# A change to a kernel

A Trainium2 kernel in raw Bass. Each change is traced through the code before it is run; then its result is given, and at the end why.

## The inputs

From the reference program:

~~~python
kernel_name = 'mk_adj_preln_d2_adj_256_422be1'
~~~

The reference program's inputs, by name, type and shape:

~~~text
x: float32 [64, 256, 256]
adj: float32 [64, 256, 256]
L0_gnn_W: float32 [256, 256]
L0_gnn_b: float32 [256]
L1_gnn_w_se: float32 [3, 256]
L1_gnn_b_se: float32 [3]
L1_gnn_conv1_w: float32 [256, 256, 1]
L1_gnn_bn1_g: float32 [256]
L1_gnn_bn1_b: float32 [256]
L1_gnn_bn1_m: float32 [256]
L1_gnn_bn1_v: float32 [256]
L1_gnn_conv2_w: float32 [256, 256, 17]
L1_gnn_bn2_g: float32 [256]
L1_gnn_bn2_b: float32 [256]
L1_gnn_bn2_m: float32 [256]
L1_gnn_bn2_v: float32 [256]
L1_gnn_w_msg: float32 [256, 256]
L1_gnn_b_msg: float32 [256]
L1_gnn_w_ih: float32 [768, 512]
L1_gnn_b_ih: float32 [768]
L1_gnn_w_hh: float32 [768, 256]
L1_gnn_b_hh: float32 [768]
~~~

## The kernel

This version passes the check below. Parts that the changes do not touch are left out, as marked.

~~~python
import math
from contextlib import ExitStack
import numpy as np
import concourse.bass as bass
from concourse import mybir
F32 = mybir.dt.float32
F32R = mybir.dt.float32r
ACT = mybir.ActivationFunctionType
ALU = mybir.AluOpType
AX_X = mybir.AxisListType.X
NT = 80
NF = NT // 2
# ... lines 13 to 46 left out
class Place:
    def __init__(self, nc, at):
        self.nc, self.at = nc, at
    def __call__(self, name, shape, dt=F32):
        t = self.nc.alloc_sbuf_tensor_at(name, shape, dt, offset=self.at)
        self.at += -(-4 * math.prod(shape[1:]) // 32) * 32
# ... lines 53 to 58 left out
    def wait_ge(self, sem, v):
        if v > self.past.get(sem.name, 0):
            self.past[sem.name] = v
            self.e.wait_ge(sem, v)
def mm3(lhs, rhs, o, first, last, pairs):
    n = 3 * len(pairs)
    i = 0
    for l, r in pairs:
        for a, c in ((0, 0), (0, 1), (1, 0)):
            yield lhs[a][l], rhs[c][r], o, first and i == 0, last and i == n - 1
            i += 1
def multiply(e, steps):
    for l, r, o, start, stop in steps:
        done = e.matmul(o, l, r, start=start, stop=stop, skip_group_check=True)
    return done
NAMES = """
# ... lines 75 to 81 stand in the diff
idf xct xchi xclo ghn gr gin gz gn tr v w nn tz dl e oo lx20 lx21 ot osb so0 so1
""".split()
def gnn_kernel(nc, x, adj, adjt, w0t, w1mt, wset, wgt, w2r, bc, cols, ftab, gtab, ttab, eye, out):
    NB = x.shape[0]
    NP, NG = NB // 2, NB // 4
    NW = -(-256 // 7)
    UNITS = 2 * -(-NW // 3)
    blocked = "(p n) (j i) (h q k) -> p h q i n j k"
# ... lines 90 to 96 stand in the diff
    with ExitStack() as ctx:
        S = {n: ctx.enter_context(nc.semaphore(n)) for n in NAMES}
        P = [ctx.enter_context(nc.psum_tensor(f"P{i}", [128, 512], F32)) for i in range(8)]
        keep = Place(nc, -(-nc.sbuf_base // 64) * 64)
        ident = keep("ident", [128, 128])
        col = keep("col", [128, 32])
        cold = keep("cold", [128, 24])
        gt = keep("gt", [128, GT_COLUMNS])
        bse, low_u, low_v = col[:, 28:29], col[:, 29:30], col[:, 30:31]
        b2, hrz, hn_b, n_b = cold[:, 6:8], cold[:, 8:12], cold[:, 12:14], col[:, 20:22]
        tt_w = keep("tt_w", [119, 567])
        third = Place(nc, keep.at)
        taps = keep("taps", [119, NW, 256])
        wg = third.hl("wg", [128, 6, 768])
        third = Place(nc, keep.at)
        wf = [keep("wf0", [128, 20, 2, 256])]
        raw_wg = [third(f"st_wg{c}", [128, 768]) for c in range(6)]
        xnf = [third(f"xnf{i}", [128, 2, 512]) for i in range(2)]
        nms = [third(f"nms{i}", [128, 2, 256]) for i in range(2)]
        xnx = [third.hl("xnx0", [128, 2, 512])]
        p1, p2, p3 = Place(nc, keep.at), Place(nc, keep.at), Place(nc, keep.at)
        ft = p1("ft", [128, 2 * NT])
        hd = [p1(f"hd{i}", [128, 2, 256]) for i in range(2)]
        ah = [p1(f"ah{i}", [128, 512]) for i in range(2)]
        w0 = p1.hl("w0", [128, 2, 256])
        w1m = p1.hl("w1m", [128, 2, 512])
        p1.at += 32
        wse = p1.hl("wse", [128, 2, 128])
        b0 = p1("b0", [128, 256])
        b1m = p1("b1m", [128, 512])
        half = p1("half", [128, 4])
        guard = p1("guard", [128, 4])
        s2t = p1("s2t", [119, NW])
        sm = [p1(f"sm{i}", [128, 64]) for i in range(7)]
        xx = p1.hl("xx", [128, 512])
        p1.at += 32
        ag = p1.hl("ag", [128, 512])
        xn = p1("xn", [128, 2, 2, 128])
        xt = [p1("xt0", [128, 512])]
        p1.at = spectra_at = keep.at + 40960
# ... lines 137 to 143 stand in the diff
        st_w0 = stage("st_w0", [128, 2, 256])
        st_w1 = stage("st_w1", [128, 2, 512])
        st_se = stage("st_se", [128, 2, 128])
        ones = stage("ones", [128, 128])
        diag = stage("diag", [128, 6, 128])
# ... lines 149 to 155 stand in the diff
        uv = p1("uv", [128, 2, 256], F32R)
        tcm = p1("tcm", [128, 2, 512])
        h1 = [p1(f"h1{i}", [128, 2, 256]) for i in range(2)]
        af = p1("af", [128, 512])
        xst = [p1(f"xst{i}", [128, 2, NT, 16]) for i in range(2)]
        xt.append(p1("xt1", [128, 512]))
        xnb = p1("xnb", [128, 4, 4, 32])
# ... lines 163 to 169 stand in the diff
        mt = [p2(f"mt{i}", [128, 256]) for i in range(2)]
        yo = [p2(f"yo{i}", [128, 512]) for i in range(4)]
        xnx.append(p3.hl("xnx1", [128, 2, 512]))
        yt = [p3(f"yt{i}", [128, 5, 128]) for i in range(4)]
        nmx = [p3.hl(f"nmx{i}", [128, 2, 512]) for i in range(2)]
        xct = [p3(f"xct{i}", [128, 2, 256]) for i in range(2)]
        xcx = [p3.hl(f"xcx{i}", [128, 2, 2, 256]) for i in range(2)]
        oo = [p3(f"oo{i}", [128, 2, 2, 256]) for i in range(2)]
        tr = p3("tr", [128, 512])
        tz = p3("tz", [128, 512])
        gn = p3("gn", [128, 512])
        nn = p3("nn", [128, 512])
# ... lines 182 to 192 stand in the diff
            return min(7, 256 - 7 * b)
        def live(i, lag, n=NB):
            return 0 <= i - lag < n
        def load_x(e, b):
            e.wait_ge(S["st0"], b - 1)
            e.wait_ge(S["x2"], b - 4)
            e.e.dma_start(xs[b % 5][:, :, :], x[b]).then_inc(S[f"ldx{b % 2}"], 16)
        def load_adj(e, b):
            e.wait_ge(S["deg0"], b - 1)
# ... lines 202 to 249 stand in the diff
                e.wait_ge(S["taps"], j - 1)
                e.e.dma_start(taps[0:n, j, :], w2r[119 * j:119 * j + n]).then_inc(S[f"tap{j % 2}"], 16)
        def spectrum_out(e, b, c):
            g, j = b // 4, b % 4
            src = P[(DFT, OUT0)[c]][:, 0:4 * NT].rearrange("p (j r) -> p r j", j=4)
            dst = xst[g % 2][:, c, :, 4 * j:4 * j + 4]
            e.wait_ge(S[f"dft{c}"], b + 1)
            for half in "ab":
                e.wait_ge(S[f"sx{half}{g % 2}"], 32 * (g // 2))
            e.e.copy(dst, src).then_inc(S[f"xe{c}"], 1)
        def message_hi(e, b):
            e.wait_ge(S["tcm0"], b + 1)
            e.wait_ge(S["tcm1"], b + 1)
            e.wait_ge(S["nmp"], b)
            e.e.activation(ms[0][:, :, :], tcm[:, :, 256:512], ACT.Relu).then_inc(S["mshi"], 1)
        def relu(e, b):
            e.wait_ge(S["tcm0"], b + 1)
            e.wait_ge(S["tcm1"], b + 1)
# ... lines 268 to 280 stand in the diff
                e.e.copy(xx[0][:, :], xt[b % 2][:, :]).then_inc(S["xxhi"], 1)
            if live(i, 4):
                b = i - 4
                m = sm[b % 7]
                e.wait_ge(S["n1b"], b + 1)
                e.wait_ge(S["xnb"], b)
                for n in range(2):
# ... lines 288 to 297 stand in the diff
            if live(i, 2):
                b = i - 2
# ... lines 300 to 312 stand in the diff
                e.wait_ge(S["ones"], 4)
                e.e.activation(uvf[0:32, :, :], P[SXN][0:32, 0:256].unsqueeze(1).broadcast_to((32, 2, 256)),
                               ACT.Identity, bias=bse[0:32, :])
# ... lines 316 to 331 stand in the diff
                b = i - 1
                m = sm[b % 7]
                e.wait_ge(S["sbias"], b + 1)
                e.wait_ge(S["agg"], b - 1)
                for n in range(2):
                    t = e.e.activation(hd[b % 2][:, n, :], xs[b % 5][:, n, :], ACT.Relu,
                                       bias=m[:, 34 + n:35 + n], scale=m[:, 32 + n:33 + n])
                t.then_inc(S["hd"], 1)
        def norm(e, m, base, done):
            st = m[:, base:base + 12].rearrange("p (t s) -> p t s", t=2)
            mv = m[:, base + 12:base + 16].rearrange("p (t s) -> p t s", t=2)
            for i in range(2):
                t = e.e.bn_aggr(mv[:, i, :], st[:, i, :])
            t.then_inc(done, 1)
        def agg_low(e, b):
            e.wait_ge(S["aghi"], b + 1)
# ... lines 348 to 355 stand in the diff
                e.wait_ge(S["normrow"], 2)
                e.wait_ge(S["bm_in"], 16)
                e.e.tensor_tensor(tcm[:, 0, :], P[CM0][:, :], b1m[:, :], ALU.add).then_inc(S["tcm0"], 1)
            for n in UNITS_BEHIND.get(i - 1, ()):
                unit_out(e, n)
            if live(i, 1):
                b = i - 1
# ... lines 363 to 371 stand in the diff
                    t = e.e.scalar_tensor_tensor(out=uv[0:96, k, :], in0=uvh[0:96, k, :], scalar=low[0:96, :],
                                                 in1=uvf[0:96, k, :], op0=ALU.mult, op1=ALU.add)
                t.then_inc(S["uv"], 1)
            for n in UNITS_INSIDE.get(i, ()):
                unit_out(e, n)
            if i == 2:
                agg_low(e, 0)
                e.wait_ge(S["chi"], 1)
                e.e.tensor_tensor(w0[1][:, :, :], st_w0[:, :, :], w0[0][:, :, :], ALU.subtract).then_inc(S["clo"], 1)
            if live(i, 3):
                b = i - 3
                m = sm[b % 7]
                e.wait_ge(S["out0"], b + 1)
                e.wait_ge(S["dd"], b + 1)
                e.wait_ge(S[f"sx2{b % 2}"], 16 * (b // 2))
                e.wait_ge(S["xn"], b - 1)
                e.wait_ge(S["b0_in"], 16)
                for n in range(2):
                    t = e.e.scalar_tensor_tensor(
                        out=x2[b % 2][:, n, :], in0=P[OUT0][:, n * 256:n * 256 + 256], scalar=m[:, 30 + n:31 + n],
                        in1=b0[:, :], op0=ALU.mult, op1=ALU.add)
                t.then_inc(S["u"], 1)
                o = x2[b % 2]
                e.wait_ge(S["u"], b + 1)
# ... lines 396 to 410 stand in the diff
                                         op0=ALU.max, op1=ALU.subtract).then_inc(S["mslo"], 1)
# ... lines 412 to 419 stand in the diff
                b = i - 3
                st = sm[b % 7][:, 40:52].rearrange("p (t s) -> p t s", t=2)
                e.wait_ge(S["x2"], b + 1)
                for n in range(2):
                    t = e.e.bn_stats(st[:, n, :], x2[b % 2][:, n, :])
                t.then_inc(S["st1"], 1)
            if live(i, 3, NB - 1):
                agg_low(e, i - 2)
            if live(i, 3):
                b = i - 3
                e.wait_ge(S["st1"], b + 1)
                norm(e, sm[b % 7], 40, S["ag1"])
            if live(i, 0):
                b = i
                m = sm[b % 7]
                st = m[:, 0:12].rearrange("p (t s) -> p t s", t=2)
                e.wait_ge(S[f"ldx{b % 2}"], loaded(b, 2))
                e.wait_ge(S["hd"], b - 6)
                e.wait_ge(S["u"], b - 6)
                e.wait_ge(S["xn"], b - 6)
                for n in range(2):
                    t = e.e.bn_stats(st[:, n, :], xs[b % 5][:, n, :])
                t.then_inc(S["st0"], 1)
                e.wait_ge(S[f"lda{b % 2}"], loaded(b, 2))
                e.e.tensor_reduce(m[:, 22:24], a_[b % 2][:, :, :], AX_X, ALU.add).then_inc(S["deg0"], 1)
                e.wait_ge(S["deg0"], i + 1)
                e.e.tensor_scalar(m[:, 24:26], m[:, 22:24], -1.0, None, ALU.is_gt)
# ... lines 447 to 454 stand in the diff
                e.e.tensor_tensor(tcm[:, 1, :], P[CM1][:, :], b1m[:, :], ALU.add).then_inc(S["tcm1"], 1)
        def moments(e, m, base, done):
            mv = m[:, base + 12:base + 16].rearrange("p (t s) -> p s t", t=2)
            e.e.tensor_tensor(m[:, base + 16:base + 18], guard[:, 0:2], mv[:, 0, :], ALU.subtract)
            e.e.tensor_tensor(m[:, base + 18:base + 20], guard[:, 2:4], mv[:, 1, :], ALU.add).then_inc(done, 1)
        def first_gpsimd(e, i):
            if live(i, 4):
                b = i - 4
                m = sm[b % 7]
                e.wait_ge(S["ag1"], b + 1)
                moments(e, m, 40, S["ag1a"])
                e.wait_ge(S["ag1a"], b + 1)
                e.e.tensor_tensor(m[:, 36:38], m[:, 58:60], half[:, 0:2], ALU.pow).then_inc(S["rs1"], 1)
                e.wait_ge(S["rs1"], b + 1)
                e.e.tensor_tensor(m[:, 38:40], m[:, 56:58], m[:, 36:38], ALU.mult).then_inc(S["n1b"], 1)
            if live(i, 1):
# ... lines 471 to 475 left out
                e.wait_ge(S["degm"], b + 1)
                e.e.tensor_tensor(m[:, 26:30], m[:, 18:22], half[:, 0:4], ALU.pow).then_inc(S["rs0"], 1)
                e.wait_ge(S["rs0"], b + 1)
                e.e.tensor_tensor(m[:, 30:32], m[:, 28:30], m[:, 24:26], ALU.mult).then_inc(S["dd"], 1)
                e.wait_ge(S["dd"], b + 1)
                e.e.tensor_tensor(m[:, 32:34], m[:, 26:28], m[:, 30:32], ALU.mult).then_inc(S["sd"], 1)
                e.wait_ge(S["sd"], b + 1)
                e.e.tensor_tensor(m[:, 34:36], m[:, 16:18], m[:, 32:34], ALU.mult).then_inc(S["sbias"], 1)
            if live(i, 10, NW):
                j = i - 10
                e.wait_ge(S[f"tap{j % 2}"], loaded(j, 2))
                e.wait_ge(S["s2t"], 2)
# ... lines 488 to 498 stand in the diff
        def first_tensor(e, i):
            if live(i, 3):
                b = i - 3
                e.wait_ge(S["aghi"], b + 1)
                e.wait_ge(S["aglo"], b + 1)
                e.wait_ge(S["u"], b)
                e.wait_ge(S["xe1"], b - 4)
                e.wait_ge(S["clo"], 1)
                for n in range(2):
                    t = multiply(e.e, mm3([{f: h[:, f * 256 + n * 128:f * 256 + n * 128 + 128] for f in range(2)}
                                           for h in ag],
# ... lines 510 to 517 stand in the diff
                e.wait_ge(S["axlo"], b + 1)
                e.wait_ge(S["nm"], b)
                for d in range(2):
                    t = multiply(e.e, mm3([{m: h[:, m, d * 128:d * 128 + 128] for m in range(2)} for h in ms],
                                          [{m: h[:, m * 256:m * 256 + 256] for m in range(2)} for h in ax],
                                          P[NMP][:, d * 256:d * 256 + 256], True, True, [(0, 0), (1, 1)]))
                t.then_inc(S["nmp"], 1)
            for n in UNITS_INSIDE.get(i, ()):
                filter_unit(e, n)
            if live(i, 2):
                b = i - 2
                e.wait_ge(S["hd"], b + 1)
                e.wait_ge(S["ah"], b + 1)
                e.wait_ge(S["aglo"], b)
                for f in range(2):
                    for m in range(2):
                        t = e.e.matmul(P[AG][:, f * 256:f * 256 + 256], hd[b % 2][:, m, f * 128:f * 128 + 128],
# ... lines 535 to 550 stand in the diff
                e.wait_ge(S["clo"], 3)
# ... lines 552 to 571 stand in the diff
                                       for h in xx],
                                      [{c: h[:, c, :] for c in range(2)} for h in w1m],
                                      P[k][:, :], True, True, [(0, 0), (1, 1)])).then_inc(S[name], 1)
            for n in UNITS_BEHIND.get(i, ()):
                filter_unit(e, n)
        def unit_parts(n):
            m = n % UNITS
# ... lines 579 to 586 stand in the diff
            e.wait_ge(S["wevd"], min(n, EARLY))
            e.wait_ge(S["wev"], n - EARLY)
        def filter_unit(e, n):
            part = n // UNITS
            c, j0, turns = unit_parts(n)
            k = unit_bank(n)
            e.wait_ge(S["taps"], NW)
            e.wait_ge(S["tt_in"], 16)
            if n < ONE_BANK:
                e.wait_ge(S["aglo"], NB)
                e.wait_ge(S["wevd"], n)
            else:
                for name in ("aglo", "uvf", "xxlo", "tcm0", "tcm1"):
                    e.wait_ge(S[name], NB)
# ... lines 601 to 637 left out
        def load_first_spectra(e):
            for name in ("x2", "hd", "deg0", "ah"):
                e.wait_ge(S[name], NB)
# ... lines 641 to 660 left out
        def spectra_sum(e, f):
# ... lines 662 to 664 left out
            e.e.tensor_tensor(xsum[f % 3][:, :, :].rearrange("p c (g t) -> p (c g) t", g=16), x[:, 0], x[:, 1],
                              ALU.add).then_inc(S["xsum"], 1)
# ... lines 667 to 680 left out
        def weights_sum(e, f):
# ... lines 682 to 686 left out
            e.e.scalar_tensor_tensor(out=wsum[f % 3][:, :, :], in0=first, scalar=-1.0, in1=w[:, 1, :, :],
                                     op0=ALU.mult, op1=ALU.subtract).then_inc(S["wsum"], 1)
# ... lines 689 to 749 left out
        def freq_out(e, f, chunk):
# ... lines 751 to 757 left out
            e.e.tensor_tensor(yo[n % 4][:, :].rearrange("p (q o) -> p q o", q=2),
                              main(chunk)[:, :].rearrange("p (q o) -> p q o", q=2),
                              mt[chunk][:, :].unsqueeze(1).broadcast_to((128, 2, 256)),
                              ALU.add).then_inc(S["ye"], 1)
# ... lines 762 to 767 left out
            e.wait_ge(S["whi"], 30)
            e.wait_ge(S["wlo"], 30)
            e.e.dma_start(raw_wg[c][:, :], wgt.rearrange("(k p) n -> k p n", p=128)[c]).then_inc(S[f"lwg{c}"], 16)
        def load_y(e, b):
            e.wait_ge(S["frq"], 2 * NF)
            e.wait_ge(S["idf"], b - 3)
            for n in (b // 32, b // 32 + 2):
                e.wait_ge(S[f"sy{n}"], 16 * (2 * NF // 4))
            for o in range(2):
                e.e.dma_start(yt[b % 4][64 * o:64 * o + 64, :, :], y_d[b].rearrange("(q p) o -> p q o", p=64)[
                    :, :, 128 * o:128 * o + 128]).then_inc(S[f"ly{b % 4}"], 16)
        def load_pair(e, p):
# ... lines 780 to 786 stand in the diff
            e.wait_ge(S["nmlov"], min(b - 1, 2))
            e.wait_ge(S["nmlop"], b - 3)
            e.e.dma_start(nms[b % 2][:, :, :].rearrange("p c t -> p (c t)"), nm_d[b]).then_inc(S[f"lnm{b % 2}"], 16)
        def out_tile(p, o, q):
            return x2l[p % 2][32 * q:32 * q + 32, o, :, :].rearrange("p n (j k) -> p n j k", k=32)
        def load_x2(e, p):
            e.wait_ge(S["frq"], 2 * NF)
            e.wait_ge(S[f"so{p % 2}"], 128 * (p // 2))
            for o in range(2):
                for q in range(4):
                    e.e.dma_start(out_tile(p, o, q), x2_v[p, o, q]).then_inc(S[f"lx2{p % 2}"], 16)
        def store_out_half(e, i, quarters):
            e.wait_ge(S["osb"], 2 * NP + i)
            for q in quarters:
                e.e.dma_start(out_v[NP - 1, 1, q][:, i], out_tile(NP - 1, 1, q)[:, i]).then_inc(
                    S[f"so{(NP - 1) % 2}"], 16)
# ... lines 803 to 817 left out
        def split_nm_hi(e, b):
            p, n = b // 2, b % 2
            e.wait_ge(S[f"lnm{b % 2}"], loaded(b, 2))
# ... lines 821 to 828 left out
        def split_xn_hi(e, p):
            e.wait_ge(S[f"lxn{p % 2}"], loaded(p, 2))
            e.wait_ge(S["gz"], 2 * (p - 1))
            e.e.copy(xnx[p % 2][0][:, :, :].rearrange("p c (i t) -> p c i t", i=2),
                     of_pair(xnf[p % 2])).then_inc(S["xnhi"], 1)
        def split_xn_lo(e, p, done):
# ... lines 835 to 837 left out
            e.e.tensor_tensor(o[1], of_pair(xnf[p % 2]), o[0], ALU.subtract).then_inc(done, 1)
# ... lines 839 to 842 left out
        def idft(e, b):
            e.wait_ge(S[f"ly{b % 4}"], 2 * loaded(b, 4))
# ... lines 845 to 847 left out
            at = idft_columns(b)
            g = 0
            for q, (first, end) in enumerate(REACHED):
                for o in range(2):
                    rows = slice(64 * o, 64 * o + 64)
                    t = e.e.matmul(P[idft_bank(b, o)][:, at + first:at + end], y[rows, q, :], gt[rows, g:g + end - first],
# ... lines 854 to 856 left out
        def branch_sum(e, b):
# ... lines 858 to 860 left out
            at = idft_columns(b)
            e.wait_ge(S[f"lxn{p % 2}"], loaded(p, 2))
            e.wait_ge(S["xclo"], b - 1)
            e.wait_ge(S["xchi"], b - 1)
            for c in range(2):
                d = e.e.scalar_tensor_tensor(out=t[:, c, :], in0=P[idft_bank(b, c)][:, at:at + 256],
                                             scalar=b2[:, c:c + 1], in1=xnf[p % 2][:, n, 256 * c:256 * c + 256],
                                             op0=ALU.add, op1=ALU.add)
# ... lines 869 to 886 left out
        def gate(e, p, o, k, n, blocks, first, last, at=0, end=512):
            xc = [h[:, :, :, :].rearrange("p c i t -> p c (i t)") for h in xcx[p % 2]]
            mov = [{**{c: xc[h][:, c, at:end] for c in range(2)},
                    **{2 + c: nmx[p % 2][h][:, c, at:end] for c in range(2)},
                    **{4 + c: xnx[p % 2][h][:, c, at:end] for c in range(2)}} for h in range(2)]
            w = [{c: h[:, c, n * 256 + o * 128:n * 256 + o * 128 + 128] for c in range(6)} for h in wg]
            return multiply(e.e, mm3(w, mov, P[k][:, 0:end - at], first, last, [(c, c) for c in blocks]))
        def gates_tensor(e, p, o, middle):
# ... lines 895 to 930 left out
            if n == 2 * NP - 1:
                e.wait_ge(S["gn"], 2 * NP)
# ... lines 933 to 936 left out
        def gates_scalar(e, p, o, middle, late):
# ... lines 938 to 949 left out
            if n == 2 * NP - 1:
# ... lines 951 to 959 left out
        def gates_vector(e, p, o, late):
# ... lines 961 to 963 left out
            e.e.scalar_tensor_tensor(out=gn[:, :], in0=tr[:, :], scalar=1.0, in1=gn[:, :],
                                     op0=ALU.add, op1=ALU.mult).then_inc(S["v"], 1)
            e.wait_ge(S["v"], n + 1)
            e.wait_ge(S["gin"], n + 1)
            e.e.tensor_tensor(gn[:, :], gn[:, :], P[IN][:, :], ALU.add).then_inc(S["w"], 1)
            late()
            e.wait_ge(S["nn"], n + 1)
            e.e.tensor_tensor(tr[:, :].rearrange("p (i t) -> p i t", i=2), xnf[p % 2][:, :, 256 * o:256 * o + 256],
                              nn[:, :].rearrange("p (i t) -> p i t", i=2), ALU.subtract).then_inc(S["dl"], 1)
            e.wait_ge(S["dl"], n + 1)
            if n == 2 * NP - 1:
                return
            e.wait_ge(S["tz"], n + 1)
            e.e.scalar_tensor_tensor(out=tz[:, :], in0=tz[:, :], scalar=1.0, in1=tr[:, :],
                                     op0=ALU.add, op1=ALU.mult).then_inc(S["e"], 1)
            e.wait_ge(S["e"], n + 1)
            e.wait_ge(S["ot"], 2 * p - 2)
            e.e.scalar_tensor_tensor(out=oo[p % 2][:, o, :, :].rearrange("p i t -> p (i t)"), in0=tz[:, :],
                                     scalar=0.5, in1=nn[:, :], op0=ALU.mult, op1=ALU.add).then_inc(S["oo"], 1)
        def out_vector(e, p, o):
# ... lines 984 to 988 left out
            e.wait_ge(S[f"lx2{p % 2}"], 8 * loaded(p, 2))
            e.e.tensor_tensor(x2l[p % 2][:, o, :, :], ot[:, :, :], x2l[p % 2][:, o, :, :], ALU.add).then_inc(S["osb"], 1)
        def last_vector(e):
            p, n = NP - 1, 2 * NP - 1
            for i in range(2):
                at, end = 256 * i, 256 * i + 256
# ... lines 995 to 997 left out
                e.e.scalar_tensor_tensor(out=tz[:, at:end], in0=tz[:, at:end], scalar=1.0, in1=tr[:, at:end],
                                         op0=ALU.add, op1=ALU.mult).then_inc(S["e"], 1)
                e.wait_ge(S["e"], n + 1 + i)
                e.e.scalar_tensor_tensor(out=o, in0=tz[:, at:end], scalar=0.5, in1=nn[:, at:end],
                                         op0=ALU.mult, op1=ALU.add).then_inc(S["oo"], 1)
                e.wait_ge(S["oo"], n + 1 + i)
                e.wait_ge(S["osb"], n)
                e.e.transpose(ot[:, i, :], o).then_inc(S["ot"], 1)
                e.wait_ge(S["ot"], n + 1 + i)
                e.wait_ge(S[f"lx2{p % 2}"], 8 * loaded(p, 2))
                e.e.tensor_tensor(x, ot[:, i, :], x, ALU.add).then_inc(S["osb"], 1)
        def first_stage_done(e):
            for name in ("nm", "nmp", "axlo", "axhi", "h1", "mslo", "cm0", "cm1", "s", "xxlo"):
# ... lines 1011 to 1018 stand in the diff
                e.wait_ge(S[name], 32 * (NG // 2))
        def last_spectra_stored(e):
            e.wait_ge(S["sxb1"], 32 * (NG // 2))
        block = ctx.enter_context(nc.Block())
        WG_LOADS = {30: (0,), 31: (1,), 34: (2,), 36: (3,), 38: (4, 5)}
        WG_HIGHS = {32: 0, 33: 1, 36: 2, 38: 3}
        @block.sync
        def _(sync):
            e = Engine(sync)
            load_x(e, 0)
            load_adj(e, 0)
            sync.dma_start(col[:, 0:31], cols).then_inc(S["col_in"], 16)
            load_adjt(e, 0)
            sync.dma_start(eye2[:, :], eye).then_inc(S["eye2_in"], 16)
# ... lines 1033 to 1037 left out
            load_adj(e, 2)
            sync.dma_start(ident[:, :], eye[:, 0:128]).then_inc(S["ident_in"], 16)
            sync.dma_start(b0[:, :], bc[:, 0, :]).then_inc(S["b0_in"], 16)
            first_sync(e, 2)
            sync.dma_start(st_w1[:, :, :], w1mt.rearrange("(k p) n -> p k n", p=128)).then_inc(S["w1_in"], 16)
            sync.dma_start(st_se[:, :, :], wset.rearrange("(k p) n -> p k n", p=128)).then_inc(S["se_in"], 16)
            sync.dma_start(b1m[:, 256:512], bc[:, 1, :]).then_inc(S["bm_in"], 16)
            first_sync(e, 3)
            first_sync(e, 4)
            sync.dma_start(tt_w[:, :], ttab).then_inc(S["tt_in"], 16)
            first_sync(e, 5)
            sync.dma_start(ft[:, :], ftab).then_inc(S["ft_in"], 16)
            for i in range(6, TURNS):
# ... lines 1051 to 1059 stand in the diff
                if f % 2 and (f + 3) // 2 < NF // 2:
                    load_spectra(e, (f + 3) // 2)
                for k in WG_LOADS.get(f, ()):
                    load_wg(e, WG[k])
                if f == 36:
                    load_pair(e, 0)
                if f > 37:
                    load_nm(e, f - 38)
                for chunk in range(2):
                    freq_store(e, f, chunk)
            for b in range(4):
                load_y(e, b)
            for p in range(2):
                load_x2(e, p)
            for p in range(NP):
                b = 2 * p
                if p + 1 < NP:
# ... lines 1077 to 1079 left out
                if p % 2 == 0 and b + 4 < NB:
# ... lines 1081 to 1084 left out
                if p and p + 1 < NP:
# ... lines 1086 to 1089 left out
            for n in range(2):
                e.wait_ge(S[f"so{n}"], 128 * (NP // 2) + 64 * n)
        @block.scalar
        def _(scalar):
# ... lines 1094 to 1118 left out
            for i in range(5, TURNS):
# ... lines 1120 to 1156 left out
            for p in range(NP):
                b, more = 2 * p, p + 1 < NP
# ... lines 1159 to 1168 left out
        def _(vector):
# ... lines 1170 to 1172 left out
            vector.tensor_scalar(cold[:, 20:24], col[:, 12:16], EPS, None, ALU.add).then_inc(S["consts"], 1)
            first_vector(e, 1)
            e.wait_ge(S["crs"], 1)
            vector.tensor_tensor(cold[:, 0:4], cold[:, 0:4], col[:, 0:4], ALU.mult).then_inc(S["consts"], 1)
            e.wait_ge(S["consts"], 2)
            vector.tensor_tensor(cold[:, 4:8], cold[:, 0:4], col[:, 8:12], ALU.mult).then_inc(S["consts"], 1)
# ... lines 1179 to 1181 left out
            vector.tensor_tensor(cold[:, 8:12], col[:, 16:20], col[:, 22:26], ALU.add).then_inc(S["consts"], 1)
            e.wait_ge(S["consts"], 5)
            vector.tensor_scalar(cold[:, 8:12], cold[:, 8:12], 0.5, None, ALU.mult)
            vector.tensor_scalar(cold[:, 12:14], col[:, 26:28], 0.5, None, ALU.mult)
# ... lines 1186 to 1188 left out
            for k in range(2):
                t = vector.tensor_tensor(st_w1[:, k, 0:256], st_w1[:, k, 0:256], s1r[:, :], ALU.mult)
# ... lines 1191 to 1198 left out
            vector.tensor_tensor(s2m[:, :, :], s2r[0:119, :].rearrange("p (j o) -> p j o", o=7),
                                 tt_w[:, 560:567].unsqueeze(1).broadcast_to((119, NW, 7)), ALU.mult).then_inc(S["s2t"], 1)
            e.wait_ge(S["s2t"], 1)
            vector.tensor_reduce(s2t[:, :], s2m[:, :, :], AX_X, ALU.add).then_inc(S["s2t"], 1)
            e.wait_ge(S["clo"], 3)
            e.wait_ge(S["s2t"], 2)
            for i in range(5, TURNS):
# ... lines 1206 to 1231 left out
            for p in range(NP):
                b, more = 2 * p, p + 1 < NP
# ... lines 1234 to 1242 left out
        def _(gpsimd):
# ... lines 1244 to 1249 left out
            gpsimd.memset(uvf[32:64, 0, :], -0.5).then_inc(S["ones"], 1)
            e.wait_ge(S["ones"], 3)
            gpsimd.memset(uvf[64:96, 1, :], -0.5).then_inc(S["ones"], 1)
# ... lines 1253 to 1260 left out
            for i in range(5, TURNS):
# ... lines 1262 to 1271 left out
            for p in range(NP - 1):
# ... lines 1273 to 1276 left out
        def _(tensor):
# ... lines 1278 to 1294 left out
            for i in range(5, TURNS):
# ... lines 1296 to 1298 left out
            for name in ("xe0", "xe1", "nm", "af"):
                e.wait_ge(S[name], NB)
# ... lines 1301 to 1306 left out
            for p in range(NP):
                b, more = 2 * p, p + 1 < NP
# ... lines 1309 to 1313 left out
def kernel(**inputs):
# ... lines 1315 to 1328 left out
    arrays = {
        "x": by_row(a["x"]),
        "adj": by_row(a["adj"]),
        "adjt": by_row(a["adj"].transpose(0, 2, 1)),
# ... lines 1333 to 1349 left out
    args = [nc.dram_tensor(n, v.shape, mybir.dt.from_np(v.dtype), kind="ExternalInput").ap()
            for n, v in arrays.items()]
    out = nc.dram_tensor("out", a["x"].shape, F32, kind="ExternalOutput").ap()
# ... lines 1353 to 1355 left out
~~~

## The check

Each version is built for the chip and then run in the instruction-level simulator with its race detector on. The run must end, and the outputs must be finite and agree with the reference within bounds. A version can fail by a data race, a semaphore race, a deadlock, NaN or inf, wrong values, a read of memory that it has not written, or a refusal by the build. The simulator fills memory that was never written with NaN and refuses most reads of bytes that still belong to an earlier tile. The race detector takes semaphore waits and drains, with what follows from them, as order. Queue order serves between TensorE's matmuls and transposes, except in the row-tile case below; on another engine it does not order a compute instruction's write after an earlier compute instruction's read, whatever the distance. It also counts as data races, when nothing orders them, two engines on one PSUM bank and 32-partition quadrant, reads included; two matmuls from different row tiles of one tiling mode into one bank and quadrant; and two Pool instructions in which different Q7 cores both read or both write the same 16 partitions, the cores being counted from each operand's start partition. A wait on an engine's compute instruction covers its earlier compute instructions. Most reads of SBUF or PSUM bytes last written under another tensor's name are refused, padding included.

## Change 1, to the kernel above

~~~diff
--- before.py
+++ after.py
@@ -75,7 +75,7 @@
 ident_in col_in eye2_in w0_in b0_in tt_in w1_in se_in bm_in ft_in gt_in tap0 tap1 s2t
 consts crs diag rows normrow w1s chi clo ones taps
 ldx0 ldx1 lda0 lda1 lat0 lat1 st0 ag0a ag0 deg0 degm rs0 dd sd sbias hd ah agg aghi aglo
-out0 u x2 sx20 sx21 st1 ag1a ag1 rs1 n1b xn xnb xt0 xt1 sxt xxhi xxlo s uvf uvh uv cm0 cm1 tcm0 tcm1 h1 mshi mslo
+out0 u x2 sx20 sx21 st1 ag1a ag1 rs1 n1b xn xnb xt0 xt1 sxn xxhi xxlo s uvf uvh uv cm0 cm1 tcm0 tcm1 h1 mshi mslo
 dist af am axhi axlo nmp nm snm dft0 dft1 xe0 xe1 sxa0 sxa1 sxb0 sxb1
 unit wev wevd lxh0 lxh1 xsum xhi xlo wsum wpart whi0 whi wlo frq com mt ye sy0 sy1 sy2 sy3
 lwg0 lwg1 lwg2 lwg3 lwg4 lwg5 wghi wg ly0 ly1 ly2 ly3 lxn0 lxn1 lnm0 lnm1 nmhi nmlov nmlop xnhi xnlov xnlop
@@ -90,7 +90,7 @@
     out_v = out.rearrange(blocked, n=2, i=32, h=2, k=32)
     x2_d = nc.dram_tensor("x2_d", (NB, 256, 256), F32, kind="Internal").ap()
     xh_d = nc.dram_tensor("xh_d", (128, 2, NF // 2, NG, 64), F32, kind="Internal").ap()
-    xn_d = nc.dram_tensor("xn_d", (NP, 128, 2, 512), F32, kind="Internal").ap()
+    xn_d = nc.dram_tensor("xn_d", (NB, 4, 128, 128), F32, kind="Internal").ap()
     x2_v = x2_d.rearrange(blocked, n=2, i=32, h=2, k=32)
     y_d = nc.dram_tensor("y_d", (NB, 4 * NT, 256), F32, kind="Internal").ap()
     nm_d = nc.dram_tensor("nm_d", (NB, 128, 512), F32, kind="Internal").ap()
@@ -137,7 +137,7 @@
         xs = [p1(f"x{i}", [128, 2, 256]) for i in range(5)]
         a_ = [p1(f"a{i}", [128, 2, 256]) for i in range(2)]
         eye2 = p1("eye2", [128, 512])
-        at = [p1(f"at{i}", [128, 512]) for i in range(7)]
+        at = [p1(f"at{i}", [128, 512]) for i in range(8)]
         x2 = [p1(f"x2{i}", [128, 2, 256]) for i in range(2)]
         uvf = p1("uvf", [128, 2, 256])
         stage = Place(nc, p1.at)
@@ -149,7 +149,9 @@
         s1r = stage("s1r", [128, 256])
         s2r = stage("s2r", [128, 7 * NW])
         s2m = stage("s2m", [119, NW, 7])
+        p1.at += 32
         ms = p1.hl("ms", [128, 2, 256])
+        p1.at += 480
         ax = p1.hl("ax", [128, 512])
         nm = p1("nm", [128, 512])
         uvh = p1("uvh", [128, 2, 256], F32R)
@@ -163,7 +165,9 @@
         wf.append(p2("wf1", [128, 20, 2, 256]))
         assert p2.at == spectra_at
         xl = [p2(f"xl{i}", [128, 32, 64]) for i in range(2)]
+        p2.at += 32
         xh = [p2.hl(f"xh{i}", [128, 2, 2, 256]) for i in range(3)]
+        p2.at += 480
         wh = [p2.hl(f"wh{i}", [128, 2, 2, 256]) for i in range(3)]
         xsum = [p2(f"xsum{i}", [128, 2, 256]) for i in range(3)]
         wsum = [p2(f"wsum{i}", [128, 2, 256]) for i in range(3)]
@@ -182,11 +186,9 @@
         ot = p3("ot", [128, 2, 256])
         x2l = [p3(f"x2l{i}", [128, 2, 2, 256]) for i in range(2)]
         DFT, OUT0, NMP, DIST, AG, SXN, CM1, CM0 = range(8)
-        TURNS = NB + 11
+        TURNS = NB + 12
         def loaded(b, ring):
             return 16 * (b // ring + 1)
-        def turned(b):
-            return 256 * (b // 2 + 1)
         def of_pair(t):
             return t[:, :, :].rearrange("p i (c t) -> p c i t", c=2)
         def parts(b):
@@ -202,48 +204,47 @@
             e.e.dma_start(a_[b % 2][:, :, :], adj[b]).then_inc(S[f"lda{b % 2}"], 16)
         def load_adjt(e, b):
             e.wait_ge(S["ah"], b - 1)
-            e.wait_ge(S["am"], b - 6)
-            e.e.dma_start(at[b % 7][:, :], adjt[b].rearrange("p t m -> p (t m)")).then_inc(S[f"lat{b % 2}"], 16)
+            e.wait_ge(S["am"], b - 7)
+            e.e.dma_start(at[b % 8][:, :], adjt[b].rearrange("p t m -> p (t m)")).then_inc(S[f"lat{b % 2}"], 16)
         def store_spectra(e, k):
             g, c, r = k // 4, k % 2, k % 4 // 2
             e.wait_ge(S[f"xe{c}"], 4 * g + 4)
             e.e.dma_start(xh_d[:, c, r * NF // 4:(r + 1) * NF // 4, g, :],
                           xst[g % 2][:, c, r * NF:(r + 1) * NF, :].rearrange("p (q s) t -> p q (s t)", s=4)).then_inc(
                               S[f"sx{'ab'[r]}{g % 2}"], 16)
-        def turn_blocks(e, b):
+        def store_blocks(e, b):
             e.wait_ge(S["xnb"], b + 1)
+            for a in range(4):
+                o = xn_d[b][:, :, 32 * a:32 * a + 32].rearrange("s (q j) i -> j (s q) i", j=32)
+                e.e.dma_start(o, xnb[32 * a:32 * a + 32, :, :, :].rearrange("j s q i -> j (s q) i")).then_inc(S["sxn"], 16)
+        def load_turned(e, b):
+            e.wait_ge(S["sxn"], 64 * (b + 1))
             e.wait_ge(S["xxlo"], b - 1)
-            e.wait_ge(S["sxt"], 16 * (b - 1))
-            o = xt[b % 2][:, :].rearrange("p (s a i) -> p s a i", s=4, a=4)
-            for a in range(4):
-                for q in range(4):
-                    e.e.dma_start(o[32 * q:32 * q + 32, :, a, :],
-                                  xnb[32 * a:32 * a + 32, :, q, :]).then_inc(S[f"xt{b % 2}"], 16)
+            e.e.dma_start(xt[b % 2][:, :].rearrange("p (s n) -> p s n", s=4),
+                          xn_d[b].rearrange("s p n -> p s n")).then_inc(S[f"xt{b % 2}"], 16)
         def first_sync(e, i):
             if live(i, 0):
                 if i + 1 < NB:
                     load_x(e, i + 1)
                     load_adj(e, i + 1)
                 load_adjt(e, i)
-            if live(i, 11, NB - 4):
-                store_spectra(e, i - 11)
-            if NB + 7 <= i < NB + 9:
+            if live(i, 5):
+                load_turned(e, i - 5)
+            if live(i, 12, NB - 4):
+                store_spectra(e, i - 12)
+            if NB + 8 <= i < NB + 10:
                 for n in range(2):
-                    store_spectra(e, NB - 4 + 2 * (i - NB - 7) + n)
+                    store_spectra(e, NB - 4 + 2 * (i - NB - 8) + n)
+            if live(i, 3):
+                b = i - 3
+                e.wait_ge(S["x2"], b + 1)
+                e.e.dma_start(x2_d[b].rearrange("(t p) c -> p t c", p=128), x2[b % 2][:, :, :]).then_inc(S[f"sx2{b % 2}"], 16)
             if live(i, 8):
                 b = i - 8
                 e.wait_ge(S["nm"], b + 1)
                 e.e.dma_start(nm_d[b], nm[:, :]).then_inc(S["snm"], 16)
             if live(i, 4):
-                b = i - 4
-                e.wait_ge(S["x2"], b + 1)
-                e.e.dma_start(x2_d[b].rearrange("(t p) c -> p t c", p=128), x2[b % 2][:, :, :]).then_inc(S[f"sx2{b % 2}"], 16)
-            if live(i, 4):
-                turn_blocks(e, i - 4)
-            if live(i, 5):
-                b = i - 5
-                e.wait_ge(S[f"xt{b % 2}"], turned(b))
-                e.e.dma_start(xn_d[b // 2][:, b % 2, :], xt[b % 2][:, :]).then_inc(S["sxt"], 16)
+                store_blocks(e, i - 4)
             if live(i, 8, NW):
                 j = i - 8
                 n = 17 * parts(j)
@@ -268,13 +269,13 @@
             e.wait_ge(S["dft1"], b - 1)
             e.e.activation(h1[b % 2][:, :, :], tcm[:, :, 0:256], ACT.Relu).then_inc(S["h1"], 1)
         def first_scalar(e, i):
-            if i >= NB + 2 and live(i, 6):
-                message_hi(e, i - 6)
+            if i >= NB + 3 and live(i, 7):
+                message_hi(e, i - 7)
+            if live(i, 7):
+                relu(e, i - 7)
             if live(i, 6):
-                relu(e, i - 6)
-            if live(i, 5):
-                b = i - 5
-                e.wait_ge(S[f"xt{b % 2}"], turned(b))
+                b = i - 6
+                e.wait_ge(S[f"xt{b % 2}"], loaded(b, 2))
                 e.wait_ge(S["cm1"], b)
                 e.wait_ge(S["cm0"], b)
                 e.wait_ge(S["s"], b)
@@ -288,10 +289,10 @@
                     t = e.e.activation(xn[:, :, n, :], x2[b % 2][:, n, :].rearrange("p (c k) -> p c k", c=2), ACT.Relu,
                                        bias=m[:, 38 + n:39 + n], scale=m[:, 36 + n:37 + n])
                 t.then_inc(S["xn"], 1)
-            if i < NB + 2 and live(i, 6):
-                message_hi(e, i - 6)
-            if live(i, 7):
-                b = i - 7
+            if i < NB + 3 and live(i, 7):
+                message_hi(e, i - 7)
+            if live(i, 8):
+                b = i - 8
                 e.wait_ge(S["nmp"], b + 1)
                 e.wait_ge(S["snm"], 16 * b)
                 e.e.copy(nm[:, :], P[NMP][:, :]).then_inc(S["nm"], 1)
@@ -300,13 +301,13 @@
                 e.wait_ge(S["agg"], b + 1)
                 e.wait_ge(S["out0"], b)
                 e.e.copy(ag[0][:, :], P[AG][:, :]).then_inc(S["aghi"], 1)
-            if live(i, 6):
-                b = i - 6
+            if live(i, 7):
+                b = i - 7
                 e.wait_ge(S["dist"], b + 1)
                 e.wait_ge(S["axlo"], b)
                 e.e.activation(af[:, :], P[DIST][:, :], ACT.Exp, scale=2.0).then_inc(S["af"], 1)
-            if live(i, 5):
-                b = i - 5
+            if live(i, 6):
+                b = i - 6
                 e.wait_ge(S["s"], b + 1)
                 e.wait_ge(S["uv"], b)
                 e.wait_ge(S["col_in"], 16)
@@ -316,16 +317,16 @@
                 e.e.activation(uvf[32:64, 1, :], P[SXN][32:64, 0:256], ACT.Square, bias=bse[32:64, :])
                 e.e.activation(uvf[64:96, 0, :], P[SXN][64:96, 0:256], ACT.Square,
                                bias=bse[64:96, :]).then_inc(S["uvf"], 1)
-            if live(i, 6):
-                b = i - 6
+            if live(i, 7):
+                b = i - 7
                 e.wait_ge(S["am"], b + 1)
                 e.wait_ge(S["nmp"], b)
                 e.e.copy(ax[0][:, :], af[:, :]).then_inc(S["axhi"], 1)
             for c in range(2):
-                if live(i, 7):
-                    spectrum_out(e, i - 7, c)
-            if live(i, 5):
-                b = i - 5
+                if live(i, 8):
+                    spectrum_out(e, i - 8, c)
+            if live(i, 6):
+                b = i - 6
                 e.wait_ge(S["uvf"], b + 1)
                 e.e.copy(uvh[0:96, :, :], uvf[0:96, :, :]).then_inc(S["uvh"], 1)
             if live(i, 1):
@@ -348,8 +349,8 @@
             e.wait_ge(S["out0"], b)
             e.e.tensor_tensor(ag[1][:, :], P[AG][:, :], ag[0][:, :], ALU.subtract).then_inc(S["aglo"], 1)
         def first_vector(e, i):
-            if live(i, 6):
-                b = i - 6
+            if live(i, 7):
+                b = i - 7
                 e.wait_ge(S["cm0"], b + 1)
                 e.wait_ge(S["mslo"], b)
                 e.wait_ge(S["h1"], b)
@@ -363,9 +364,9 @@
                 e.wait_ge(S[f"lat{b % 2}"], loaded(b, 2))
                 e.wait_ge(S["agg"], b - 1)
                 e.wait_ge(S["eye2_in"], 16)
-                e.e.tensor_tensor(ah[b % 2][:, :], at[b % 7][:, :], eye2[:, :], ALU.add).then_inc(S["ah"], 1)
-            if live(i, 6):
-                b = i - 6
+                e.e.tensor_tensor(ah[b % 2][:, :], at[b % 8][:, :], eye2[:, :], ALU.add).then_inc(S["ah"], 1)
+            if live(i, 7):
+                b = i - 7
                 e.wait_ge(S["uvh"], b + 1)
                 e.wait_ge(S["dist"], b)
                 for k, low in ((0, low_u), (1, low_v)):
@@ -396,15 +397,15 @@
                 e.wait_ge(S[f"ldx{b % 2}"], loaded(b, 2))
                 e.e.scalar_tensor_tensor(out=o[:, :, :], in0=o[:, :, :], scalar=0.0, in1=xs[b % 5][:, :, :],
                                          op0=ALU.max, op1=ALU.add).then_inc(S["x2"], 1)
-            if live(i, 5):
-                b = i - 5
+            if live(i, 6):
+                b = i - 6
                 e.wait_ge(S["xxhi"], b + 1)
                 e.wait_ge(S["cm1"], b)
                 e.wait_ge(S["cm0"], b)
                 e.wait_ge(S["s"], b)
                 e.e.tensor_tensor(xx[1][:, :], xt[b % 2][:, :], xx[0][:, :], ALU.subtract).then_inc(S["xxlo"], 1)
-            if live(i, 6):
-                b = i - 6
+            if live(i, 7):
+                b = i - 7
                 e.wait_ge(S["mshi"], b + 1)
                 e.wait_ge(S["nmp"], b)
                 e.e.scalar_tensor_tensor(out=ms[1][:, :, :], in0=tcm[:, :, 256:512], scalar=0.0, in1=ms[0][:, :, :],
@@ -412,8 +413,7 @@
             if live(i, 4):
                 b = i - 4
                 e.wait_ge(S["xn"], b + 1)
-                if b:
-                    e.wait_ge(S[f"xt{(b - 1) % 2}"], turned(b - 1))
+                e.wait_ge(S["sxn"], 64 * b)
                 e.e.transpose(xnb[:, :, :, :].rearrange("p s q i -> p (s q i)"),
                               xn[:, :, :, :].rearrange("p c t k -> p (c t k)")).then_inc(S["xnb"], 1)
             if live(i, 3):
@@ -447,8 +447,8 @@
                 e.e.tensor_scalar(m[:, 20:22], m[:, 22:24], 1.0, TINY, ALU.add, ALU.max).then_inc(S["degm"], 1)
                 e.wait_ge(S["st0"], i + 1)
                 norm(e, sm[i % 7], 0, S["ag0"])
-            if live(i, 5):
-                b = i - 5
+            if live(i, 6):
+                b = i - 6
                 e.wait_ge(S["cm1"], b + 1)
                 e.wait_ge(S["mslo"], b)
                 e.wait_ge(S["h1"], b)
@@ -488,11 +488,11 @@
                 n = 17 * parts(j)
                 e.e.tensor_scalar(taps[0:n, j, :], taps[0:n, j, :], s2t[0:n, j:j + 1], None,
                                   ALU.mult).then_inc(S["taps"], 1)
-            if live(i, 6):
-                b = i - 6
+            if live(i, 7):
+                b = i - 7
                 e.wait_ge(S["af"], b + 1)
                 e.wait_ge(S[f"lat{b % 2}"], loaded(b, 2))
-                e.e.tensor_tensor(af[:, :], af[:, :], at[b % 7][:, :], ALU.mult).then_inc(S["am"], 1)
+                e.e.tensor_tensor(af[:, :], af[:, :], at[b % 8][:, :], ALU.mult).then_inc(S["am"], 1)
                 e.wait_ge(S["axhi"], b + 1)
                 e.wait_ge(S["nmp"], b)
                 e.e.tensor_tensor(ax[1][:, :], af[:, :], ax[0][:, :], ALU.subtract).then_inc(S["axlo"], 1)
@@ -510,8 +510,8 @@
                                           [{f: h[:, f, :] for f in range(2)} for h in w0],
                                           P[OUT0][:, n * 256:n * 256 + 256], True, True, [(0, 0), (1, 1)]))
                 t.then_inc(S["out0"], 1)
-            if live(i, 7):
-                b = i - 7
+            if live(i, 8):
+                b = i - 8
                 e.wait_ge(S["mshi"], b + 1)
                 e.wait_ge(S["mslo"], b + 1)
                 e.wait_ge(S["axhi"], b + 1)
@@ -535,16 +535,16 @@
                                        ah[b % 2][:, m * 256:m * 256 + 256], start=m == 0, stop=m == 1,
                                        skip_group_check=True)
                 t.then_inc(S["agg"], 1)
-            if live(i, 6):
-                b = i - 6
+            if live(i, 7):
+                b = i - 7
                 e.wait_ge(S["uv"], b + 1)
                 e.wait_ge(S["af"], b)
                 for m in range(2):
                     t = e.e.matmul(P[DIST][:, m * 256:m * 256 + 256], uv[0:96, 0, m * 128:m * 128 + 128],
                                    uv[0:96, 1, :], start=True, stop=True, skip_group_check=True)
                 t.then_inc(S["dist"], 1)
-            if live(i, 5):
-                b = i - 5
+            if live(i, 6):
+                b = i - 6
                 e.wait_ge(S["xxhi"], b + 1)
                 e.wait_ge(S["xxlo"], b + 1)
                 e.wait_ge(S["uvf"], b)
@@ -552,20 +552,20 @@
                 multiply(e.e, mm3([{c: h[:, c, :] for c in range(2)} for h in wse],
                                   [{c: h[:, c * 256:c * 256 + 256] for c in range(2)} for h in xx],
                                   P[SXN][:, 0:256], True, True, [(0, 0), (1, 1)])).then_inc(S["s"], 1)
-            if live(i, 7):
-                b = i - 7
+            if live(i, 8):
+                b = i - 8
                 e.wait_ge(S["h1"], b + 1)
                 e.wait_ge(S["ft_in"], 16)
                 for c, k in ((0, DFT), (1, OUT0)):
                     if c == 1:
-                        e.wait_ge(S["u"], min(b + 5, NB))
+                        e.wait_ge(S["u"], min(b + 6, NB))
                     e.wait_ge(S[f"xe{c}"], b)
                     for n in range(2):
                         t = e.e.matmul(P[k][:, n * 2 * NT:n * 2 * NT + 2 * NT], h1[b % 2][:, n, c * 128:c * 128 + 128],
                                        ft[:, :], start=True, stop=True, skip_group_check=True)
                     t.then_inc(S[f"dft{c}"], 1)
-            if live(i, 5):
-                b = i - 5
+            if live(i, 6):
+                b = i - 6
                 for k, n, name, freed in ((CM1, 1, "cm1", "tcm1"), (CM0, 0, "cm0", "tcm0")):
                     e.wait_ge(S[freed], b)
                     multiply(e.e, mm3([{c: h[:, c * 256 + n * 128:c * 256 + n * 128 + 128] for c in range(2)}
@@ -579,8 +579,8 @@
             j = 3 * (m % (UNITS // 2))
             return m // (UNITS // 2), j, min(3, NW - j)
         ONE_BANK, EARLY = 6, 10
-        UNITS_INSIDE = {NB + 3: (1,), NB + 4: (3,), NB + 5: (5,)}
-        UNITS_BEHIND = {NB + 2: (0,), NB + 3: (2,), NB + 4: (4,), NB + 5: (6, 7, 8, 9)}
+        UNITS_INSIDE = {NB + 4: (1,), NB + 5: (3,), NB + 6: (5,)}
+        UNITS_BEHIND = {NB + 3: (0,), NB + 4: (2,), NB + 5: (4,), NB + 6: (6, 7, 8, 9)}
         def unit_bank(n):
             return AG if n < ONE_BANK else 4 + n % 4
         def units_out(e, n):
@@ -780,7 +780,8 @@
             e.wait_ge(S["whi"], 30)
             e.wait_ge(S["wlo"], 30)
             e.wait_ge(S["dl"], 2 * (p - 1))
-            e.e.dma_start(xnf[p % 2][:, :, :], xn_d[p]).then_inc(S[f"lxn{p % 2}"], 16)
+            e.e.dma_start(xnf[p % 2][:, :, :].rearrange("p i (s n) -> p (i s) n", s=4),
+                          xn_d[2 * p:2 * p + 2].rearrange("i s p n -> p (i s) n")).then_inc(S[f"lxn{p % 2}"], 16)
         def load_nm(e, b):
             e.wait_ge(S["whi"], 30)
             e.wait_ge(S["wlo"], 30)
@@ -1011,8 +1012,8 @@
                 e.wait_ge(S[name], NB)
             for name in ("sx20", "sx21"):
                 e.wait_ge(S[name], 16 * (NB // 2))
-            for name in ("sxt", "snm"):
-                e.wait_ge(S[name], 16 * NB)
+            e.wait_ge(S["snm"], 16 * NB)
+            e.wait_ge(S["sxn"], 64 * NB)
             for name in ("xe0", "xe1"):
                 e.wait_ge(S[name], NB)
             for name in ("sxa0", "sxa1", "sxb0"):
@@ -1051,9 +1052,9 @@
                 first_sync(e, i)
                 if i == NB + 2:
                     sync.dma_start(gt[:, :], gtab).then_inc(S["gt_in"], 16)
-                if i == NB + 4:
+                if i == NB + 5:
                     load_first_spectra(e)
-                if i == NB + 7:
+                if i == NB + 8:
                     load_last_spectra(e)
             first_stage_done(e)
             for f in range(NF):
~~~

### Trace

1. The diff, in order.
- NAMES: `sxt` becomes `sxn`.
- `xn_d` becomes (NB, 4, 128, 128).
- The `at` ring goes from 7 to 8 tiles. Pads of 32 and 480 bytes appear around `ms`/`ax` and `xh`/`wh`.
- TURNS becomes NB + 12; `turned` is removed.
- `load_adjt`: ring 8, `am` wait b - 7.
- `turn_blocks` is replaced by `store_blocks` (SBUF to DRAM) and `load_turned` (DRAM to `xt`). `first_sync` is reordered and spectra stores are shifted.
- Scalar: lag 5 goes to 6, 6 to 7, 7 to 8, including `nm` and `spectrum_out`.
- Vector: the same shift; the transpose waits on `sxn`.
- Pool: `am`/`axlo` go to lag 7.
- Tensor: NMP to lag 8, DIST to 7, SXN and CM to 6, DFT to 8 with `u` wait `min(b + 6, NB)`.
- UNITS tables shift by one; `load_pair`, `first_stage_done` and the spectra load turns follow.

2. Does the DRAM route give the same layout? The old form gave xt[32q+j, s, a, i] = xnb[32a+j, s, q, i]. `store_blocks` writes xn_d[b][s, 32q+j, 32a+i] from xnb[32a+j, s, q, i]. `load_turned` sets xt[p, s, n] = xn_d[b][s, p, n], the same value. The (s q) merge is legal: q steps 4096 elements with count 4, and s steps 16384 = 4*4096. The SBUF side keeps partitions in dim 0. The layout agrees.

3. Is `sxn` shared by stores in flight together? Four DMAs of 16 give 64 per b. The transpose of b waits `sxn` >= 64*b, and stores of b wait `xnb` >= b+1, so stores of b follow the full landing of b-1. On the sync queue, `load_turned(i-5)` stands before `store_blocks(i-4)`, so its wait for 64*(i-4) sees exactly that total. The Trainium skill (DMA page) makes the full count the proof of landing. The same wait protects `xnb` from being overwritten during its store.

4. `xt` ring: `load_turned(b)` waits `xxlo` >= b-1, so item b-2 has been read by vector, and `xxlo` itself waited for `xxhi`. Both readers are covered. Scalar's wait `loaded(b, 2)` is 16*(b//2+1), matching one DMA per item.

5. `load_pair`: xnf viewed as p (i s) n has steps 128 and counts 8, 128. The source (i s) merges because i steps 4*16384. Sync has already waited for 64*NB. Shapes match.

6. `at` ring: `load_adjt(i)` waits `am` >= i-7, hence item i-8, the previous user of slot i%8, is finished. `am(i-8)` belongs to Pool turn i-1 now that the lag is 7. Readers `ah` and `am` stay within eight slots.

7. `sm` ring of 7: its shown uses reach at most lag 4, so the shift does not reach it.

8. P[OUT0] carries two things: out0 (lag 3) and the second DFT half (now lag 8). Tensor order in a turn is out0(i-3), nmp(i-8), agg, dist, s, then dft0 and dft1 of i-8. The handover waits are:
- out0(b): `e.wait_ge(S["xe1"], b - 4)`, printed between the hunks at 488 and 510, not changed.
- dft1(b): `e.wait_ge(S["u"], min(b + 6, NB))`, changed from b + 5.
- xe1(b): `spectrum_out` waits `dft1` >= b+1, now on scalar turn b+8.

9. Does the unchanged b - 4 still fit the new lag? Before the change, at turn 8, out0(5) waits `xe1` >= 1. dft1(0) was issued at turn 7, its `u` wait being 5, met by u(4) at turn 7. So `xe1` reached 1 from turn 7's work.

10. After the change: at turn 7, `live(7, 8)` is 0 <= -1, false, so no DFT has been issued. At turn 8, `first_tensor` opens with `live(i, 3)`, b = 5. Its waits are `aghi` >= 6, `aglo` >= 6, `u` >= 5, and `xe1` >= 1. The last is above zero for the first time, since b = 4 gave 0. The first increment of `xe1` is `spectrum_out(e, 0, 1)` on scalar turn 8, which waits `dft1` >= 1. The only increment of `dft1` for item 0 is in tensor turn 8, after out0(5) on the same queue. Tensor is stopped at the wait, so it never gets there.

11. Could another path release it? dft1(0) also asks `u` >= min(6, NB) = 6. `u` reaches 6 with item 5, and vector's u(5) waits `out0` >= 6, which is out0(5) itself. So the cycle closes even without the queue position: out0(5) needs xe1(0), xe1(0) needs dft1(0), dft1(0) needs u(5), u(5) needs out0(5). The general form is out0(i-3) waiting for item i-8 of `xe1`, produced only in the same turn. `Engine.wait_ge` drops a wait only when its value is not above one already passed; `xe1` at 1 is new. The `xe1` increment is printed only in `spectrum_out`.

12. Does NB allow b = 5? The `p c (g t)` view with g=16, and `load_y` using b // 32 with offsets 0 and 2, point to 64 items; b = 5 is live. The caller lines of the tensor block are left out, but `for i in range(5, TURNS)` is printed and includes turn 8.

13. The other moved waits, briefly. `nm` at scalar turn i and its store at sync turn i are in the same turn, with the store ahead of `store_blocks(i-4)`. nmp(i-8) needs `mshi`, `mslo`, `axlo` of turn i-1, so this alone makes no cycle; it sits behind out0 on tensor, though. dist(i-7) reads `uv` of vector turn i, whose `uvh(i-7)` came on scalar turn i-1. `store_spectra(i-12)` for k = 0 waits `xe` >= 4 at turn 12, where item 3 is produced by turn 11. None of these precedes turn 8.

14. Weighing: the DRAM round trip and its rings hold in the printed lines. The P[OUT0] handover does not. The wait value `b - 4` of out0 no longer agrees with the DFT lag of 8 and the `b + 6` wait, and the cycle is met on every schedule at turn 8. The forecast is that tensor stops before out0(5), scalar and vector stop behind it, and the run ends as a deadlock.

Verdict before the run: it deadlocks (chance of passing: 3 in 100).

### Result

The version deadlocked.

~~~text
DeadlockException: Deadlock detected!
simulate(): machine quiescent with 31 timeline(s) still parked — deadlock:
  core 0 I-12306: parked on SemWait { wait: SyncWait { sync_type: semaphore, id: 173, ant_name: Some("af"), wait_mode: sem_ge_imm, wait_value: Some(2), wait_reg: None }, receive_overhead_ns: 8 }
  core 0 I-14454: parked on SemWait { wait: SyncWait { sync_type: semaphore, id: 183, ant_name: Some("xe1"), wait_mode: sem_ge_imm, wait_value: Some(1), wait_reg: None }, receive_overhead_ns: 29 }
  core 0 I-2953: parked on SemWait { wait: SyncWait { sync_type: semaphore, id: 177, ant_name: Some("nmp"), wait_mode: sem_ge_imm, wait_value: Some(1), wait_reg: None }, receive_overhead_ns: 8 }
~~~

## Trying a fix

Steps 10 and 11 found it: I-14454, parked on `xe1` at 1, is out0(5) at turn 8. The waits on `af` at 2 and `nmp` at 1 are stopped behind it; only 3 of 31 are shown. The wait must name item b - 6, so `b - 5`.

~~~diff
--- before.py
+++ after.py
@@ -503,5 +503,5 @@
                 e.wait_ge(S["aglo"], b + 1)
                 e.wait_ge(S["u"], b)
-                e.wait_ge(S["xe1"], b - 4)
+                e.wait_ge(S["xe1"], b - 5)
                 e.wait_ge(S["clo"], 1)
                 for n in range(2):
~~~

At turn i, out0(i-3) now waits for `xe1` of item i-9, copied on scalar turn i-1. That is the last DFT half written to P[OUT0] before it, so the bank stays guarded, and dft1(i-8) still waits for u(i-3). The other printed waits fit their new lags by the same count. The remaining risk is a second fault behind the deadlock, in space or in the left-out tail; it is small beside this. Chance of passing: 89 in 100.

The patched version passed the check.

The run confirms the handover of P[OUT0] with the new lag; it was not run on a chip. The patch cures the fault: `b - 5` still makes out0 wait for the `xe1` copy of the last DFT half written to that bank, so it gives up no order that the bank needs and no part of the change. The printed lines show no other place to mend. The run tested all hunks together, so none is proven alone.

## Why change 1 failed

The code decides the rule: an in-order queue cannot wait for an increment that depends, directly or through another engine, on work that it issues later. Before the change out0(i-3) asked for the `xe1` of item i-8, whose DFT tensor had issued one turn earlier with lag 7, so `b - 4` both guarded P[OUT0] and could be met. A chip would hang too, as the Trainium skill's page on hangs lists unsatisfiable semaphore waits as a cause; not run.

The trace in hindsight. The forecast was right, and steps 10 and 11 decided it. One sentence is false: step 13 ends that none of its waits precedes turn 8, but with lag 7 dist(0) and uv(0) already run at turn 7, with uvh(0) at turn 6. Their waits are met there, so the verdict does not change. Step 12 inferred 64 items from `g=16` and `b // 32`, and the tensor caller's turns before 5 are left out; the parked wait on `xe1` at 1 confirms that b = 5 is reached. The patched version changes only this wait, so the `sxn` round trip, the `xt` and `at` rings and the `load_pair` view, closed in steps 2 to 6, pass the check as they stand.

To carry over. When pipeline lags are shifted, recompute every wait between stages whose distance changes, such as those on a shared PSUM bank, the unchanged lines included. At the first turn where such a wait exceeds zero, check that the increment it needs does not depend, through any engine, on work issued later on the waiting queue or on the waiting instruction itself.
